# A change to a kernel

A Trainium2 kernel in raw Bass for eight cores. Each change is traced through the code before it is run; then its result is given, and at the end why.

## The inputs

From the reference program:

~~~python
kernel_name = 'mk_recurrent_d4_jaxref_1024_0c06dc'
~~~

The reference program's inputs, by name, type and shape, before any split over the cores:

~~~text
L0_attn_x: float32 [8, 2048, 1024]
L0_attn_W_in: float32 [1024, 4096]
L0_attn_conv_w: float32 [2048, 1, 4]
L0_attn_conv_b: float32 [2048]
L0_attn_W_x: float32 [2048, 96]
L0_attn_W_dt: float32 [64, 2048]
L0_attn_b_dt: float32 [2048]
L0_attn_A_log: float32 [2048, 16]
L0_attn_D: float32 [2048]
L0_attn_W_out: float32 [2048, 1024]
L0_ffn_U1: float32 [1024, 256]
L0_ffn_V1: float32 [256, 4096]
L0_ffn_b1: float32 [4096]
L0_ffn_U2: float32 [4096, 256]
L0_ffn_V2: float32 [256, 1024]
L0_ffn_b2: float32 [1024]
L1_attn_Wq_l: float32 [1024, 1024]
L1_attn_Wk_l: float32 [1024, 1024]
L1_attn_Wv_l: float32 [1024, 1024]
L1_attn_Wo_l: float32 [1024, 1024]
L1_attn_Wq_g: float32 [1024, 1024]
L1_attn_Wk_g: float32 [1024, 1024]
L1_attn_Wv_g: float32 [1024, 1024]
L1_attn_Wo_g: float32 [1024, 1024]
L1_ffn_Wr: float32 [8, 1024]
L1_ffn_We: float32 [8, 1024, 1024]
L2_attn_w_qkv: float32 [3072, 1024]
L2_attn_w_out: float32 [1024, 1024]
L2_ffn_gate_w: float32 [8, 1024]
L2_ffn_w1: float32 [8, 1024, 4096]
L2_ffn_w2: float32 [8, 4096, 1024]
L3_attn_wq: float32 [1024, 1024]
L3_attn_bq: float32 [1024]
L3_attn_wk: float32 [1024, 1024]
L3_attn_bk: float32 [1024]
L3_attn_wv: float32 [1024, 1024]
L3_attn_bv: float32 [1024]
L3_attn_wo: float32 [1024, 1024]
L3_attn_bo: float32 [1024]
L3_ffn_W_r: float32 [1024, 1024]
L3_ffn_W_k: float32 [1024, 1024]
L3_ffn_W_v: float32 [1024, 1024]
L3_ffn_mu_r: float32 [1024]
L3_ffn_mu_k: float32 [1024]
~~~

## The kernel

This version passes the check below. Parts that the changes do not touch are left out, as marked.

~~~python
import numpy as np
from contextlib import ExitStack, contextmanager
import concourse.bass as bass
import concourse.mybir as mybir
from concourse.bass_utils import run_bass_kernel_spmd
F32 = mybir.dt.float32
BF16 = mybir.dt.bfloat16
I32 = mybir.dt.int32
U32 = mybir.dt.uint32
AF = mybir.ActivationFunctionType
ALU = mybir.AluOpType
AX = mybir.AxisListType
D = 1024
T = 2048
# ... lines 15 to 17 left out
NH = 16
HD = 64
NTT = T // 128
class Prog:
# ... lines 22 to 29 left out
        self.seen = {e: {} for e in self.ENG}
# ... lines 31 to 37 left out
    def new_sem(self, name):
        if name not in self.names:
            self.names.add(name)
            self.scopes[-1].append(name)
        return name
# ... lines 43 to 85 left out
    def dma(self, eng, sem, out, in_, *after, slow=False):
        return self.start(eng, sem, lambda e: e.dma_start(
            out=out, in_=in_, allow_slow_non_contiguous=slow), *after)
# ... lines 89 to 97 left out
    def scatter(self, sem, dst_d, idx, in_, *after, last_row=None):
        skip = {} if last_row is None else {"bounds_check": last_row, "oob_is_err": False}
        return self.start("gpsimd", sem, lambda e: e.indirect_dma_start(
            dst_d, bass.IndirectOffsetOnAxis(ap=idx.bitcast(U32), axis=0), in_, None, **skip), *after)
# ... lines 102 to 108 left out
    def mm(self, out, lhsT, rhs, start, stop, *after, tok=False):
        return self.op("tensor", lambda e: e.matmul(out, lhsT, rhs, start=start, stop=stop),
                       *after, tok=tok)
    def tp(self, out, in_, ident, *after, tok=False):
        return self.op("tensor", lambda e: e.transpose(out, in_, ident), *after, tok=tok)
    def act(self, out, in_, func, *after, bias=0.0, scale=1.0):
        return self.op("scalar", lambda e: e.activation(
            out=out, in_=in_, func=func, bias=bias, scale=scale), *after)
# ... lines 117 to 122 left out
    def tt(self, eng, out, in0, in1, op, *after):
        return self.op(eng, lambda e: e.tensor_tensor(
            out=out, in0=in0, in1=in1, op=op), *after)
# ... lines 126 to 128 left out
    def cp(self, eng, out, in_, *after):
        if eng == "scalar":
            return self.act(out, in_, AF.Copy, *after)
        return self.op(eng, lambda e: e.tensor_copy(out=out, in_=in_), *after)
    def ms(self, eng, out, val, *after):
        return self.op(eng, lambda e: e.memset(out, val), *after)
    def rec(self, out, in_, *after):
        return self.op("vector", lambda e: e.reciprocal(out=out, in_=in_), *after)
class Ring:
    def __init__(self, bufs, sems=None):
        self.bufs = bufs
        self.sems = sems
        self.free = [[] for _ in bufs]
        self.i = -1
    def take(self):
        self.i = (self.i + 1) % len(self.bufs)
        return self.i, self.bufs[self.i], self.free[self.i]
    def done(self, i, *toks):
        self.free[i] = list(toks)
def build_program(active=(0, 1, 2, 3)):
    nc = bass.Bass("TRN2", target_bir_lowering=False)
    es = ExitStack()
    def din(name, shape, dtype=F32):
        return nc.dram_tensor(name, shape, dtype, kind="ExternalInput").ap()
    x_in = din("x", [T, D])
    W = {}
# ... lines 155 to 169 left out
    for nm in ("q_l", "k_l", "v_l", "o_l", "q_g", "k_g", "v_g", "o_g"):
# ... lines 171 to 178 left out
    for nm in ("q", "k", "v", "o"):
# ... lines 180 to 186 left out
    for nm, shape, dt in (("k_blk", [128, 128], F32), ("k_low", [128, 128], F32),
                          ("k_bits", [128, 32], I32), ("k_iota", [128, 512], F32),
                          ("k_tok", [128, NTT, 2], F32), ("k_sel2", [2, 2], F32),
                          ("k_selc", [8, 8, 128], F32), ("k_vmask", [128, D], F32),
                          ("k_ltri", [128, 128], F32), ("k_tokid", [128, NTT], I32)):
        W[nm] = din(nm, shape, dt)
    y_out = nc.dram_tensor("y", [T, D], F32, kind="ExternalOutput").ap()
    P = Prog(nc, es)
# ... lines 195 to 205 left out
    def sb(st, name, shape, dt):
        return st.enter_context(nc.sbuf_tensor(name, shape, dt))
    def ps(st, name, n, cols=512, dt=F32):
        return [st.enter_context(nc.psum_tensor(f"{name}{i}", [128, cols], dt))
                for i in range(n)]
    def ring(st, name, n, shape, dt, dma=False):
        bufs = [sb(st, f"{name}{i}", shape, dt) for i in range(n)]
        sems = [P.new_sem(f"{name}{i}") for i in range(n)] if dma else None
        return Ring(bufs, sems)
    def load(rg, eng, src, view=None, extra=()):
        i, buf, free = rg.take()
        dst = buf[:] if view is None else view(buf)
        return i, buf, P.dma(eng, rg.sems[i], dst, src, free, list(extra))
    def ln_tiles(st, tag, x_d, emit_tile, x_tok=()):
# ... lines 220 to 246 left out
        for tt in range(5):
            fetch(tt)
        for tt in range(NTT + 1):
# ... lines 250 to 253 left out
    def ln_transposed(tag, x_d, xnT, x_tok=(), xn_d=None):
        with P.phase() as st:
# ... lines 256 to 260 left out
            def emit_tile(tt, ob, a, release):
# ... lines 262 to 265 left out
                ev = P.cp("scalar", xnT[:, :, tt * 128:(tt + 1) * 128],
# ... lines 267 to 277 left out
    def build_wT(stage, pt, w_rows, dst, engs=("vector", "scalar"), first=()):
        toks = []
        for rb in range(8):
# ... lines 281 to 287 left out
            ev = P.cp(engs[rb % 2], dst[:, :, rb * 128:(rb + 1) * 128],
# ... lines 289 to 294 left out
    def col_load(eng, sem, dst, vec):
        return P.dma(eng, sem, dst, vec.rearrange("(k p) -> p k", p=128), slow=True)
    def norm_ctx(pC, last, cfree, cu, rc, bc, cb, rs_d, out_rows):
        i, cub, free = cu.take()
        a = P.cp("vector", cub[:], pC[0:65, :], last, free)
        cfree[:] = [a]
        r, rcb, rf = rc.take()
        t = P.dma("sync", rc.sems[r], rcb[:].rearrange("p (q k) -> p q k", q=1),
                  cub[64:65, :].rearrange("q (p k) -> q p k", k=8), a, rf)
        yield
        b_ = P.rec(rcb[:], rcb[:], t)
        t2 = P.dma("sync", P.new_sem(rc.sems[r] + "d"),
                   rs_d[r].rearrange("(p k) -> p k", k=8), rcb[:], b_)
        yield
        j, bcb, f2 = bc.take()
        t3 = P.dma("sync", bc.sems[j], bcb[:], bcast_rows(rs_d[r], 1024, 64), t2, f2)
        rc.done(r, t3)
        yield
        m, cbb, f3 = cb.take()
        o = P.tt("gpsimd", cbb[:], cub[0:64, :], bcb[:], ALU.mult, t3, f3)
        cu.done(i, o, t)
        bc.done(j, o)
# ... lines 317 to 322 stand in the diff
                gens.remove(g)
    def layer0_new(x_d, y_d):
        TC = 512
        g_d = nc.dram_tensor("l0_g", [T, D], BF16).ap()
        xc_d = nc.dram_tensor("l0_xc", [DI, T], BF16).ap()
        bc_d = nc.dram_tensor("l0_bc", [2 * DS, T], BF16).ap()
        win_v = W["l0_win"].rearrange("(k p) m -> p k m", p=128)
        with P.phase() as st0:
# ... lines 331 to 335 left out
            for j, nm in ((4, "l0_convb"), (5, "l0_bdt"), (6, "l0_d")):
                P.dma("sync", "l0c", cols[:, :, j:j + 1],
                      W[nm].rearrange("(k p one) -> p k one", p=128, one=1), slow=True)
# ... lines 339 to 364 left out
            with P.phase() as st:
# ... lines 366 to 400 left out
                def gate():
                    for nb in range(4):
                        c0 = nb * 512
# ... lines 404 to 444 left out
                        for t4 in range(4):
# ... lines 446 to 460 left out
                            w = P.dma("sync", gb.sems[gi], g_d[c0 + t4 * 128:c0 + (t4 + 1) * 128, :], gbb[:], a)
# ... lines 462 to 516 left out
                for nb in range(4):
# ... lines 518 to 526 left out
                    w = P.dma("sync", bcs.sems[i], bc_d[:, bs], bb[:], b_)
# ... lines 528 to 536 left out
            with P.phase() as st:
# ... lines 538 to 548 left out
                wo = sb(st, "l0wo", [128, 16, D], BF16)
# ... lines 550 to 569 left out
                cfree = [[] for _ in range(8)]
# ... lines 571 to 591 left out
                def prep(m):
# ... lines 593 to 599 left out
                    i, eb, ef = ea.take()
# ... lines 601 to 651 left out
                def carry_out():
                    c, p, hi, hb, t, a = carries.pop(0)
                    e_ = P.cp("scalar", hst[:, c, 2 * p:2 * p + 2], hb[:, :, TC - 1], t)
# ... lines 655 to 730 left out
                two = []
# ... lines 732 to 740 left out
                for m in range(NM):
# ... lines 742 to 747 left out
                    for p in range(8):
# ... lines 749 to 754 left out
                        hi, hb, hf = hR.take()
# ... lines 756 to 802 left out
    def layer1_new(x_d, y_d):
        NE, CAP, NS = 8, 769, 7
        SL = NS * 128
        xn_d = nc.dram_tensor("l1_xn", [T, D], BF16).ap()
        ctx_d = nc.dram_tensor("l1_ctx", [D, T], BF16).ap()
        tok_d = nc.dram_tensor("l1_tok", [NE * SL, 1], I32).ap()
        eo_d = nc.dram_tensor("l1_eo", [NE * CAP, D], BF16).ap()
        with P.phase() as st1:
            dsti = sb(st1, "l1_dst", [128, NTT, 2], I32)
            dstg = sb(st1, "l1_dsg", [128, NTT, 2], I32)
            wts = sb(st1, "l1_wts", [128, NTT, 2], F32)
            zi = sb(st1, "l1_zi", [128, NE * SL // 128], I32)
            gcb = sb(st1, "l1_gcb", [8, 2, D], BF16)
            selc = sb(st1, "l1_selc", [8, 8, 128], BF16)
            xnT = sb(st1, "l1_xnT", [128, 8, T], BF16)
            P.new_sem("l1z")
            a = P.ms("vector", zi[:], 0)
            P.new_sem("l1y")
# ... lines 821 to 827 stand in the diff
            phA = P.phase()
            stA = phA.__enter__()
            wr = sb(stA, "l1wr", [8, D], BF16)
            io8 = sb(stA, "l1io", [128, 8], F32)
            ltr = sb(stA, "l1ltr", [128, 128], F32)
            toki = sb(stA, "l1tk", [128, NTT], I32)
            wb3 = [sb(stA, f"l1w{n}", [128, 8, D], BF16) for n in "vqk"]
# ... lines 835 to 841 left out
            for n, nm in enumerate(("v", "q", "k")):
                P.new_sem(f"l1w{n}")
                tw3.append(P.dma("gpsimd", f"l1w{n}", wb3[n][:],
                                 W["l1_w" + nm + "_l"].rearrange("(k p) m -> p k m", p=128)))
# ... lines 846 to 848 left out
                    out=mT[:, 0, dc, :], in_=xnT[:, dc, :].rearrange("p (c t) -> p c t", c=8), axis=AX.X))
            with P.phase() as st:
                pS = Ring([st.enter_context(nc.psum_tensor(f"l1S{i}", [128, 1024], F32))
# ... lines 852 to 868 stand in the diff
                i8 = sb(st, "l1i8", [128, NTT, 8], U32)
                fi = sb(st, "l1fi", [128, NTT, 2], F32)
                oh = sb(st, "l1oh", [128, 2, NTT, 8], F32)
# ... lines 872 to 884 left out
                def route():
# ... lines 886 to 955 left out
                    b_ = P.stt(d1[:], d1[:], float(NE * NS), kp[:], ALU.mult, ALU.add, b_, a)
                    b_ = P.tt("vector", d1[:], d1[:], po[:], ALU.add, b_, c)
                    tds = P.cp("vector", dsti[:], d1[:], b_)
                    for tt in range(NTT):
                        for j in range(2):
                            P.scatter("l1s", tok_d, dsti[:, tt, j:j + 1], toki[:, tt:tt + 1],
                                      tds, tz0, tk_, last_row=NE * SL - 1)
                        yield
# ... lines 964 to 970 stand in the diff
                        for kk in range(8):
# ... lines 972 to 979 stand in the diff
                pair = {}
                def project(p):
                    iq, Qb, qfree = Qa.take()
                    ik, Kb, kfree = Ka.take()
                    tq, tk = [], []
                    for n, dst, dfree, tl_ in ((1, Qb, qfree, tq), (2, Kb, kfree, tk)):
                        for nb in range(4):
                            k, pb_, free = pP.take()
                            for kk in range(8):
                                last = P.mm(pb_[:], wb3[n][:, kk, p * 128:(p + 1) * 128],
                                            xnT[:, kk, nb * 512:(nb + 1) * 512],
                                            kk == 0, kk == 7, free, tw3[n], tok=(kk == 7))
                            a = P.cp("vector", dst[:, nb * 512:(nb + 1) * 512], pb_[:], last, dfree)
# ... lines 993 to 997 left out
                tiles = [(h, c2_) for h in range(NH) for c2_ in range(4)]
                ex = {}
                cfree = []
                def emit_S(n):
# ... lines 1002 to 1005 left out
                    for u in range(4):
                        ch, jt = c2_ * 2 + u // 2, u % 2
                        last = P.mm(pb_[:, u * 256:(u + 1) * 256],
                                    Kb[r0:r0 + 64, ch * 256 + jt * 128:ch * 256 + (jt + 1) * 128],
                                    Qb[r0:r0 + 64, ch * 256:(ch + 1) * 256],
                                    True, True, free, tq, tk, tok=(u == 3))
                    i, eb, efree = eR.take()
                    a = P.act(eb[:], pb_[:], AF.Exp, last, efree, scale=0.125)
                    pS.done(k, a)
                    ex[n] = (i, eb, a)
# ... lines 1016 to 1018 left out
                def emit_AV(n):
                    h, c2_ = tiles[n]
                    i, eb, t = ex.pop(n)
# ... lines 1022 to 1034 stand in the diff
                gen = None
                LAG = 2
                for n in range(len(tiles) + LAG):
                    if n < len(tiles):
# ... lines 1039 to 1049 left out
                    step_all(norms)
# ... lines 1051 to 1053 left out
                while norms:
                    step_all(norms)
                P.barrier()
# ... lines 1057 to 1072 stand in the diff
                sT = sb(st, "l1sT", [128, 8, 8], BF16)
                sTf = sb(st, "l1sTf", [128, 8, 8], F32)
                qT = sb(st, "l1gqT", [128, 8, 8], BF16)
# ... lines 1076 to 1089 left out
                gv_d = nc.dram_tensor("l1_gv", [8, D], BF16).ap()
# ... lines 1091 to 1097 left out
                def gather(n):
                    j, gb, gfree = xg.take()
                    gq.append((j, gb, P.gather(xg.sems[j], gb[:], xn_d, ti[:, n:n + 1], gfree, tti)))
                tq_ = []
                def turn():
# ... lines 1103 to 1109 left out
                    ev = P.cp("vector", xb_[:].rearrange("p k t -> p (k t)"), pb_[:], last, free)
                    pt.done(k, ev)
                    tq_.append((i, xb_, ev))
                NT_ = NE * NS
                for n in range(3):
                    gather(n)
                P.new_sem("l1m")
# ... lines 1117 to 1132 stand in the diff
                        yield
                    tm = P.ts("vector", mT[:].rearrange("p a k c -> p (a k c)"),
                              mT[:].rearrange("p a k c -> p (a k c)"), 1.0 / 256, None, ALU.mult, None, tm)
# ... lines 1136 to 1148 left out
                    yield from small(wo, mcb, lambda p_, l: P.tt("vector", sTf[:], p_, mT[:, 0], ALU.add, l, tm), two, tmc)
                    ts_ = out.pop()
                    tsb = P.cp("vector", sT[:], sTf[:], ts_)
# ... lines 1152 to 1220 left out
                    for hf in range(2):
                        k, pb_, free = pg.take()
                        for q4 in range(4):
                            kk = hf * 4 + q4
                            last = P.tp(pb_[0:8, q4 * 128:(q4 + 1) * 128], sTf[:, kk, :], identf[:],
                                        ts_, tid, free, tok=(q4 == 3))
# ... lines 1227 to 1229 left out
                        for kk in range(8):
                            last = P.mm(pb_[0:8, :], cgT[:, kk, :], wg[0][:, kk, hf * 512:(hf + 1) * 512],
# ... lines 1232 to 1235 left out
                        pg.done(k, t2)
                        hs = slice(hf * 512, (hf + 1) * 512)
                        a = P.cp("vector", gcb[:, 0, hs], gcf[:, hs], t2)
# ... lines 1239 to 1244 stand in the diff
                    e_, s7 = divmod(n, NS)
                    if s7 == 0:
                        wi, wb, tw = wq_.pop(0)
# ... lines 1248 to 1254 left out
                    for hf in range(2):
# ... lines 1256 to 1260 left out
                        ev = P.cp("scalar" if hf else "vector", ob[0:rows, hs], pb_[0:rows, :], last, of)
                        po_.done(k, ev)
                        if hf == 0:
                            ev0 = ev
                    xT.done(i, last)
                    next(sm_, None)
                    w = P.dma("sync", ob_.sems[q], eo_d[e_ * CAP + s7 * 128:e_ * CAP + s7 * 128 + rows, :],
# ... lines 1268 to 1276 left out
            with P.phase() as st:
# ... lines 1278 to 1285 left out
                def back(tt):
                    out = []
                    for j in range(2):
                        i, gb, free = rg.take()
                        out.append((i, gb, P.gather(rg.sems[i], gb[:], eo_d, dstg[:, tt, j:j + 1], free)))
# ... lines 1291 to 1331 left out
    def layer2_new(x_d, y_d):
        NE, KC = 8, 512
        xn_d = nc.dram_tensor("l2_xn", [T, D], BF16).ap()
        ctx_d = nc.dram_tensor("l2_ctx", [D, T], BF16).ap()
        o_d = nc.dram_tensor("l2_o", [T, D], F32).ap()
        tok_d = nc.dram_tensor("l2_tok", [NE * KC + NE * (T + 4), 2], I32).ap()
        with P.phase() as st2:
            lst = sb(st2, "l2_lst", [128, NE * 4, 2], I32)
            idx_i = sb(st2, "l2_idx", [128, NE * 4], I32)
            gat = sb(st2, "l2_gat", [128, NE * 4], F32)
# ... lines 1342 to 1348 stand in the diff
                    "(k p) f -> p k f", p=128)[:, :, fc * 512:(fc + 1) * 512])
                w1q.append((i, b_, t))
            zt = P.ms("gpsimd", zer[:], 0.0)
            P.new_sem("l2z")
            phA = P.phase()
            stA = phA.__enter__()
            xnT = sb(stA, "l2_xnT", [128, 8, T], BF16)
            stage = ring(stA, "l2sg", 4, [128, D], BF16, dma=True)
            gw = sb(stA, "l2gw", [8, D], BF16)
            P.new_sem("l2c")
            tg = P.dma("gpsimd", "l2c", gw[:], W["l2_gw"])
            first = [load(stage, "gpsimd", W["l2_wqkv"][2 * D + 128 * rb:2 * D + 128 * rb + 128, :])
                     for rb in range(4)]
# ... lines 1362 to 1369 stand in the diff
                out=tri[:], in_=tri[:], pattern=[[1, 128]], compare_op=ALU.is_ge,
                fill=0.0, channel_multiplier=-1), ta)
            identf = sb(stA, "l2_idf", [128, 128], F32)
            ta = P.ms("vector", identf[:], 1.0)
# ... lines 1374 to 1376 left out
            probs = sb(stA, "l2_probs", [128, NTT, 8], F32)
            with P.phase() as st:
                pt = Ring(ps(st, "l2pt", 2, 1024, BF16))
                pm = Ring(ps(st, "l2pm", 4))
                pl = Ring(ps(st, "l2pl", 2))
# ... lines 1382 to 1384 left out
                nm = sb(st, "l2nm", [128, NTT], F32)
# ... lines 1386 to 1400 left out
                a = P.op("vector", lambda e: e.reduce_max(out=nm[:], in_=lgp, axis=AX.X), last)
                a = P.tt("vector", lg[:], lgp, nm[:].unsqueeze(2).to_broadcast([128, NTT, 8]),
                         ALU.subtract, a)
                pl.done(k, a)
                a = P.act(lg[:], lg[:], AF.Exp, a)
# ... lines 1406 to 1409 left out
                for tt in range(NTT):
                    for hf in range(2):
                        k, pb_, free = pm.take()
                        for kk in range(8):
# ... lines 1414 to 1421 stand in the diff
                pS = Ring([st.enter_context(nc.psum_tensor(f"l2S{i}", [128, 1024], F32))
                           for i in range(2)])
                pC = st.enter_context(nc.psum_tensor("l2C", [128, 1024], F32))
                pP = Ring(ps(st, "l2P", 2))
                wt = ring(st, "l2wt", 3, [128, 8, 128], BF16)
# ... lines 1427 to 1438 stand in the diff
                bits = sb(st, "l2bits", [128, 32], I32)
                cand = sb(st, "l2cand", [128, 1], I32)
                tmp = sb(st, "l2tmp", [128, 1], I32)
# ... lines 1442 to 1451 left out
                rf = sb(st, "l2rf", [128, 3, NTT, 8], F32)
                dst = sb(st, "l2dst", [128, NTT, 8], I32)
                pay = sb(st, "l2pay", [128, NTT, 8, 2], I32)
# ... lines 1455 to 1462 stand in the diff
                P.dma("sync", "l2d", io8[:], W["k_iota"][:, 0:8])
                tc_ = P.dma("sync", "l2d", toki[:], W["k_tokid"])
                def route():
# ... lines 1466 to 1472 left out
                    P.ms("vector", on[:], 1.0)
                    a = P.ms("vector", cand[:], 0)
# ... lines 1475 to 1531 left out
                    b_ = P.ts("vector", rf[:, 1], rank[:], 0.0, None, ALU.max, None, trk)
                    b_ = P.cp("vector", dst[:], rf[:, 1], b_)
                    c = P.ts("vector", ri[:, 0], dst[:], 127, None, ALU.bitwise_and, None, b_)
                    d = P.ts("vector", ri[:, 1], dst[:], 7, None, ALU.logical_shift_right, None, b_)
                    yield
                    c = P.cp("vector", rf[:, 1], ri[:, 0], c, d)
                    d = P.cp("vector", rf[:, 2], ri[:, 1], d)
                    c = P.stt(rf[:, 1], rf[:, 1], 32.0, rf[:, 2], ALU.mult, ALU.add, c, d)
                    d = P.cp("vector", dst[:, :, 0:1], toki[:].unsqueeze(2), tc_, b_)
                    d = P.cp("vector", rf[:, 2], dst[:, :, 0:1].to_broadcast([128, NTT, 8]), c, d)
                    d = P.stt(rf[:, 2], io8[:].unsqueeze(1).to_broadcast([128, NTT, 8]), float(T), rf[:, 2],
                              ALU.mult, ALU.add, d)
                    d = P.stt(rf[:, 2], rf[:, 2], float(NE * KC), rf[:, 0], ALU.add, ALU.mult, d, a)
                    a = P.tt("vector", rf[:, 1], rf[:, 1], rf[:, 2], ALU.add, c, d)
                    a = P.stt(rf[:, 1], io8[:].unsqueeze(1).to_broadcast([128, NTT, 8]), 4.0, rf[:, 1],
                              ALU.mult, ALU.add, a, tc_)
                    tds = P.cp("vector", dst[:], rf[:, 1], a)
                    P.cp("vector", pay[:, :, :, 0], toki[:].unsqueeze(2).to_broadcast([128, NTT, 8]), tc_)
                    tpy = P.cp("vector", pay[:].bitcast(F32)[:, :, :, 1], probs[:], tpr)
# ... lines 1551 to 1562 stand in the diff
                def project(p):
                    iq, Qb, qfree = Qa.take()
                    ik, Kb, kfree = Ka.take()
                    tq, tk = [], []
                    for off, dst, dfree, tl_ in ((0, Qb, qfree, tq), (D, Kb, kfree, tk)):
# ... lines 1568 to 1576 left out
                        ev = P.cp("vector", wtb[:].rearrange("p k m -> p (k m)"), pv, last, wfree)
                        pP.done(k, ev)
                        yield
                        for nb in range(4):
# ... lines 1581 to 1592 left out
                def build_wo():
                    for rb in range(8):
# ... lines 1595 to 1603 left out
                        ev = P.cp("vector", wo[:, :, rb * 128:(rb + 1) * 128],
# ... lines 1605 to 1610 left out
                cfree = []
                def emit_S(n):
                    h, ih, jt = tiles[n]
                    iq, Qb, tq, ik, Kb, tk = pair[h // 2]
                    r0 = (h % 2) * 64
                    c0 = max(0, jt * 128 - ih * 1024)
                    k, pb_, free = pS.take()
                    last = None
                    for b2 in range(2):
                        lo, hi = max(c0, b2 * 512), b2 * 512 + 512
                        if lo >= hi:
                            continue
                        last = P.mm(pb_[:, lo:hi], Kb[r0:r0 + 64, jt * 128:(jt + 1) * 128],
                                    Qb[r0:r0 + 64, ih * 1024 + lo:ih * 1024 + hi],
                                    True, True, free, tq, tk, tok=(b2 == 1))
                    i, eb, efree = eR.take()
                    a = P.act(eb[:, c0:1024], pb_[:, c0:1024], AF.Exp, last, efree, scale=0.125)
                    pS.done(k, a)
                    if jt * 128 >= ih * 1024:
                        a = P.tt("vector", eb[:, c0:c0 + 128], eb[:, c0:c0 + 128], tri[:],
                                 ALU.mult, a, ttri)
                    ex[n] = (i, eb, a, c0)
                    if h % 2 == 1 and ih == 1 and jt == 15:
                        Qa.done(iq, last)
                        Ka.done(ik, last)
                def emit_AV(n):
                    h, ih, jt = tiles[n]
                    i, eb, t, c0 = ex.pop(n)
                    for b2 in range(2):
# ... lines 1640 to 1651 stand in the diff
                gen = None
                rt_ = route()
                LAG = 3
                for n in range(len(tiles) + LAG):
                    if n < len(tiles):
                        h, ih, jt = tiles[n]
                        if h % 2 == 0 and ih == 0 and jt == 0:
                            if gen is not None:
                                for _ in gen:
# ... lines 1661 to 1668 stand in the diff
                    if n >= LAG:
                        emit_AV(n - LAG)
                    step_all(norms)
                for _ in rt_:
                    pass
                while norms:
                    step_all(norms)
                P.barrier()
            phA.__exit__(None, None, None)
            with P.phase() as st:
                pt = Ring(ps(st, "l2xt", 1, 1024, BF16))
                ph = Ring(ps(st, "l2xh", 3))
                po = Ring(ps(st, "l2xo", 4))
                xg = ring(st, "l2xg", 4, [128, D], BF16, dma=True)
                xT = ring(st, "l2xgT", 2, [128, 8, KC], BF16)
                w2 = ring(st, "l2w2", 6, [128, 8, 512], BF16, dma=True)
                hT = sb(st, "l2hT", [128, 32, KC], BF16)
                hfree = []
                ou = ring(st, "l2ou", 6, [128, D], F32, dma=True)
                eb = {}
                def gather(ex):
                    i, xb_, free = xT.take()
                    toks = []
                    for b4 in range(4):
                        j, gb, gfree = xg.take()
                        c = ex * 4 + b4
                        toks.append((j, gb, P.gather(xg.sems[j], gb[:], xn_d, idx_i[:, c:c + 1], gfree)))
                    eb[ex] = (i, xb_, free, toks)
                def turn(ex):
                    i, xb_, free, toks = eb[ex]
                    out = []
                    for b4, (j, gb, tl) in enumerate(toks):
# ... lines 1701 to 1705 left out
                        ev = P.cp("vector", xb_[:, :, b4 * 128:(b4 + 1) * 128],
                                  pb_[:].rearrange("p (k t) -> p k t", k=8), last, free)
                        pt.done(k, ev)
                        out.append(ev)
                    eb[ex] = (i, xb_, out)
                w2q = []
                def load2(ex, hf, fc):
                    i, b_, t = load(w2, "gpsimd", W["l2_w2"][ex].rearrange(
                        "(f p) d -> p f d", p=128)[:, fc * 8:(fc + 1) * 8, hf * 512:(hf + 1) * 512])
# ... lines 1715 to 1720 stand in the diff
                for ex in range(NE):
                    i, xb_, tx = eb.pop(ex)
                    hts = []
                    for fc in range(8):
                        wi, wb, tw = w1q.pop(0)
                        for f4 in range(4):
# ... lines 1727 to 1730 left out
                            a = P.act(hT[:, fc * 4 + f4, :], pb_[:], AF.Gelu, last, hfree)
                            ph.done(k, a)
                            hts.append(a)
                        w1.done(wi, last)
                        n1g = ex * 8 + fc + 6
                        if n1g < NE * 8:
                            load1(n1g // 8, n1g % 8)
                    xT.done(i, last)
                    if ex + 1 < NE:
# ... lines 1740 to 1743 left out
                    for hf in range(2):
                        chunks = []
                        for pr_ in range(2):
# ... lines 1747 to 1764 left out
                            for u in range(2):
# ... lines 1766 to 1772 left out
                                if hf == 1:
                                    prev = list(sc_t) if b4 == 0 else []
                                    c = ex * 4 + b4
                                    w = P.scatter_add(ou.sems[oi], o_d, idx_i[:, c:c + 1], ob[:], a, prev)
# ... lines 1777 to 1784 left out
            with P.phase() as st:
                pm = Ring(ps(st, "l2om", 6))
                cT = sb(st, "l2cT", [128, 8, T], BF16)
                ctk = []
                for nb in range(4):
                    P.new_sem(f"l2ct{nb}")
# ... lines 1791 to 1825 left out
    def layer3_new(x_d, y_d):
        g_d = nc.dram_tensor("l3_g", [T, D], BF16).ap()
        ctx_d = nc.dram_tensor("l3_ctx", [D, T], BF16).ap()
        with P.phase() as st3:
            xnT = sb(st3, "l3_xnT", [128, 8, T], BF16)
            ln_transposed("l3", x_d, xnT)
            V = sb(st3, "l3_V", [128, NTT, NH, 65], BF16)
# ... lines 1833 to 1837 left out
            ones1 = P.ms("gpsimd", V[:, :, :, 64:65].rearrange("p a b c -> p (a b c)"), 1.0)
            with P.phase() as st:
# ... lines 1840 to 1856 left out
                for tt in range(NTT):
                    for hf in range(2):
# ... lines 1859 to 1863 left out
                        ev = P.tt("vector", V[:, tt, hf * 8:hf * 8 + 8, 0:64],
# ... lines 1865 to 1883 left out
                for nb in range(4):
                    c0 = nb * 512
# ... lines 1886 to 1920 left out
                    for t4 in range(4):
                        tt = nb * 4 + t4
                        gi, gb, gfree = g2.take()
                        for hf in range(2):
# ... lines 1925 to 1938 left out
                            j, ob, f3 = o2.take()
# ... lines 1940 to 1950 left out
            wo = xnT[:, 0:4, :].rearrange("p a (b t) -> p (a b) t", b=2)
            to = []
            with P.phase() as st:
                pS = Ring([st.enter_context(nc.psum_tensor(f"l3S{i}", [128, 1024], F32))
                           for i in range(2)])
                pC = st.enter_context(nc.psum_tensor("l3C", [128, 1024], F32))
# ... lines 1957 to 1967 left out
                cu = ring(st, "l3cu", 2, [65, 1024], F32)
                rc = ring(st, "l3rc", 2, [128, 8], F32, dma=True)
                rs_d = nc.dram_tensor("l3_rs", [2, 1024], F32).ap()
                norms = []
                bc = ring(st, "l3bc", 1, [64, 1024], F32, dma=True)
                cb = ring(st, "l3cb", 2, [64, 1024], BF16, dma=True)
# ... lines 1974 to 1982 left out
                def project(pr):
# ... lines 1984 to 2023 left out
                    for u in range(2):
# ... lines 2025 to 2048 left out
                        for v in range(2):
                            rg, n, dst, dfree = bufs[u][v]
                            for l_ in range(2):
                                row = 64 + 2 * v + l_
                                w_ = P.dma("sync", rg.sems[n], dst[row:row + 1, :].rearrange("q (j p) -> q j p", p=128),
# ... lines 2054 to 2162 left out
            with P.phase() as st:
# ... lines 2164 to 2169 left out
                for nb in range(4):
                    P.new_sem(f"l3ct{nb}")
# ... lines 2172 to 2237 left out
    same = p[:, None] // 16 == p[None, :] // 16
# ... lines 2239 to 2259 left out
    for core in range(8):
# ... lines 2261 to 2268 left out
~~~

## The check

Each version is built for the chip and then run in the instruction-level simulator with its race detector on. The run must end, and the outputs must be finite and agree with the reference within bounds. A version can fail by a data race, a semaphore race, a deadlock, NaN or inf, wrong values, a read of memory that it has not written, or a refusal by the build. The simulator fills memory that was never written with NaN and refuses most reads of bytes that still belong to an earlier tile. The race detector takes semaphore waits and drains, with what follows from them, as order. Queue order serves between TensorE's matmuls and transposes, except in the row-tile case below; on another engine it does not order a compute instruction's write after an earlier compute instruction's read, whatever the distance. It also counts as data races, when nothing orders them, two engines on one PSUM bank and 32-partition quadrant, reads included; two matmuls from different row tiles of one tiling mode into one bank and quadrant; and two Pool instructions in which different Q7 cores both read or both write the same 16 partitions, the cores being counted from each operand's start partition. A wait on an engine's compute instruction covers its earlier compute instructions. Most reads of SBUF or PSUM bytes last written under another tensor's name are refused, padding included.

## Change 1, to the kernel above

~~~diff
--- before.py
+++ after.py
@@ -317,6 +317,27 @@
         yield
         w = P.dma("sync", cb.sems[m], out_rows, cbb[:], o)
         cb.done(m, w)
+    def v_cols(V, jt, h):
+        return V[:, jt, h // 2, h % 2 * 64:h % 2 * 64 + 128]
+    def v_store(V, tt, hf):
+        return V[:, tt, hf * 4:hf * 4 + 4, :].rearrange("p a (b c) -> p a b c", b=3)[:, :, 0:3:2, :]
+    def norm_act(pC, h, last, cfree, cu, rr, cb, out_rows):
+        c0 = h % 2 * 64
+        i, cub, free = cu.take()
+        a = P.cp("vector", cub[:], pC[:], last, free)
+        cfree[:] = [a]
+        yield
+        j, rb, rf = rr.take()
+        b_ = P.act(rb[c0:c0 + 64, :], cub[64 - c0:128 - c0, :], AF.Ln, a, rf)
+        b_ = P.act(rb[c0:c0 + 64, :], rb[c0:c0 + 64, :], AF.Exp, b_, scale=-1.0)
+        yield
+        m, cbb, f3 = cb.take()
+        o = P.tt("gpsimd", cbb[c0:c0 + 64, :], cub[c0:c0 + 64, :], rb[c0:c0 + 64, :], ALU.mult, b_, f3)
+        cu.done(i, o)
+        rr.done(j, o)
+        yield
+        w = P.dma("sync", cb.sems[m], out_rows, cbb[c0:c0 + 64, :], o)
+        cb.done(m, w)
     def step_all(gens):
         for g in list(gens):
             if next(g, "end") == "end":
@@ -821,7 +842,7 @@
             tz0 = P.dma("sync", "l1z", tok_d.rearrange("(p k) o -> p (k o)", p=128), zi[:], a)
             tz = P.dma("gpsimd", "l1y", selc[:], W["k_selc"])
             mT = sb(st1, "l1_mT", [128, 2, 8, 8], F32)
-            we = ring(st1, "l1we", 2, [128, 8, D], BF16, dma=True)
+            we = ring(st1, "l1we", 1, [128, 8, D], BF16, dma=True)
             wq_ = []
             def load_we(e_):
                 wq_.append(load(we, "gpsimd", W["l1_we"][e_].rearrange("(k p) m -> p k m", p=128)))
@@ -852,17 +873,15 @@
                            for i in range(2)])
                 pC = st.enter_context(nc.psum_tensor("l1C", [128, 1024], F32))
                 pP = Ring(ps(st, "l1P", 2))
-                V = sb(st, "l1_V", [128, NTT, NH, 65], BF16)
+                V = sb(st, "l1_V", [128, NTT, 8, 192], BF16)
                 Qa = ring(st, "l1Q", 2, [128, T], BF16)
                 Ka = ring(st, "l1K", 2, [128, T], BF16)
                 eR = ring(st, "l1e", 3, [128, 1024], BF16)
                 norms = []
-                cu = ring(st, "l1cu_", 3, [65, 1024], F32)
-                rc = ring(st, "l1rc", 3, [128, 8], F32, dma=True)
-                bc = ring(st, "l1bc", 2, [64, 1024], F32, dma=True)
-                cb = ring(st, "l1cb", 2, [64, 1024], BF16, dma=True)
-                rs_d = nc.dram_tensor("l1_rs", [3, 1024], F32).ap()
-                ones1 = P.ms("gpsimd", V[:, :, :, 64:65].rearrange("p a b c -> p (a b c)"), 1.0)
+                cu = ring(st, "l1cu_", 3, [128, 1024], F32)
+                rr = ring(st, "l1rr", 2, [128, 1024], F32)
+                cb = ring(st, "l1cb", 2, [128, 1024], BF16, dma=True)
+                ones1 = P.ms("gpsimd", V[:, :, :, 64:128], 1.0)
                 wrT = sb(st, "l1wrT", [128, 8, 8], BF16)
                 lg = sb(st, "l1lg", [128, NTT, 8], F32)
                 v8 = sb(st, "l1v8", [128, NTT, 8], F32)
@@ -964,7 +983,6 @@
                 rt_ = route()
                 next(rt_)
                 load_we(0)
-                load_we(1)
                 for tt in range(NTT):
                     for hf in range(2):
                         k, pb_, free = pP.take()
@@ -972,8 +990,8 @@
                             last = P.mm(pb_[:], xnT[:, kk, tt * 128:(tt + 1) * 128],
                                         wb3[0][:, kk, hf * 512:(hf + 1) * 512], kk == 0, kk == 7,
                                         free, tw3[0], tok=(kk == 7))
-                        ev = P.cp("scalar", V[:, tt, hf * 8:hf * 8 + 8, 0:64],
-                                  pb_[:].rearrange("p (h e) -> p h e", h=8), last)
+                        ev = P.cp("scalar", v_store(V, tt, hf),
+                                  pb_[:].rearrange("p (a b c) -> p a b c", a=4, b=2), last)
                         pP.done(k, ev)
                         next(rt_, None)
                 tv = ev
@@ -1022,13 +1040,13 @@
                     o = (c2_ % 2) * 512
                     for u in range(4):
                         ch, jt = c2_ * 2 + u // 2, u % 2
-                        last = P.mm(pC[0:65, o + (u // 2) * 256:o + (u // 2 + 1) * 256],
-                                    V[:, ch * 2 + jt, h, :], eb[:, u * 256:(u + 1) * 256],
+                        last = P.mm(pC[:, o + (u // 2) * 256:o + (u // 2 + 1) * 256],
+                                    v_cols(V, ch * 2 + jt, h), eb[:, u * 256:(u + 1) * 256],
                                     jt == 0, jt == 1, t, ones1, tv,
                                     cfree if c2_ % 2 == 0 else None, tok=(u == 3))
                     eR.done(i, last)
                     if c2_ % 2 == 1:
-                        norms.append(norm_ctx(pC, last, cfree, cu, rc, bc, cb, rs_d, ctx_d[
+                        norms.append(norm_act(pC, h, last, cfree, cu, rr, cb, ctx_d[
                             64 * h:64 * h + 64, (c2_ // 2) * 1024:(c2_ // 2 + 1) * 1024]))
                 for _ in project(0):
                     pass
@@ -1057,16 +1075,14 @@
             phA.__exit__(None, None, None)
             cT = sb(st1, "l1_cT", [128, 8, T], BF16)
             wo = sb(st1, "l1_wo", [128, 8, D], BF16)
-            P.new_sem("l1wo")
-            two = P.dma("gpsimd", "l1wo", wo[:], W["l1_wo_l"].rearrange("(k p) m -> p k m", p=128))
             ctk = []
-            for nb in range(4):
-                P.new_sem(f"l1ct{nb}")
-                ctk.append(P.dma("sync", f"l1ct{nb}", cT[:, :, nb * 512:(nb + 1) * 512],
-                                 ctx_d.rearrange("(k p) t -> p k t", p=128)[:, :, nb * 512:(nb + 1) * 512]))
+            two = []
             with P.phase() as st:
                 pt = Ring(ps(st, "l1xt", 2, 1024, BF16))
                 po_ = Ring(ps(st, "l1xo", 4))
+                more = ring(st, "l1wf", 1, [128, 8, D], BF16, dma=True)
+                we = Ring(we.bufs + more.bufs, we.sems + more.sems)
+                we.i = 0
                 pg = Ring(ps(st, "l1pg", 2))
                 wg = [sb(st, f"l1g{n}", [128, 8, D], BF16) for n in "qkv"]
                 mcb = sb(st, "l1mcb", [128, 8, 8], BF16)
@@ -1117,16 +1133,26 @@
                 P.new_sem("l1go")
                 tmk = P.dma("gpsimd", "l1m", msk[:], W["k_vmask"])
                 twg = []
-                for n, nm in enumerate(("q", "k", "v")):
+                P.new_sem("l1wo")
+                for n in range(4):
+                    P.new_sem(f"l1ct{n}")
                     P.new_sem(f"l1g{n}")
-                    twg.append(P.dma("gpsimd", f"l1g{n}", wg[n][:],
-                                     W["l1_w" + nm + "_g"].rearrange("(k p) m -> p k m", p=128)))
                 a = P.ms("vector", identf[:], 1.0)
                 tid = P.op("gpsimd", lambda e: e.affine_select(
                     out=identf[:], in_=identf[:], pattern=[[-1, 128]], compare_op=ALU.is_equal,
                     fill=0.0, channel_multiplier=1), a)
                 tgcs = []
                 def summaries():
+                    for nb in range(4):
+                        ctk.append(P.dma("sync", f"l1ct{nb}", cT[:, :, nb * 512:(nb + 1) * 512],
+                                         ctx_d.rearrange("(k p) t -> p k t", p=128)[:, :, nb * 512:(nb + 1) * 512]))
+                        yield
+                    two.append(P.dma("gpsimd", "l1wo", wo[:], W["l1_wo_l"].rearrange("(k p) m -> p k m", p=128)))
+                    yield
+                    for n, nm in enumerate(("q", "k", "v")):
+                        twg.append(P.dma("gpsimd", f"l1g{n}", wg[n][:],
+                                         W["l1_w" + nm + "_g"].rearrange("(k p) m -> p k m", p=128)))
+                        yield
                     for dc in range(8):
                         tm = P.op("vector", lambda e, dc=dc: e.reduce_sum(
                             out=mT[:, 1, dc, :], in_=cT[:, dc, :].rearrange("p (c t) -> p c t", c=8), axis=AX.X), ctk)
@@ -1239,6 +1265,7 @@
                         tgc = P.tt("vector", gcb[:, 1, hs], gcf[:, hs], gcb[:, 0, hs], ALU.subtract, a)
                         yield
                     tgcs.append(tgc)
+                load_we(1)
                 sm_ = summaries()
                 turn()
                 for n in range(NT_):
@@ -1342,7 +1369,7 @@
             zer = sb(st2, "l2_zero", [128, D], F32)
             wo = sb(st2, "l2wo", [128, 8, D], BF16)
             to = []
-            w1 = ring(st2, "l2w1", 6, [128, 8, 512], BF16, dma=True)
+            w1 = ring(st2, "l2w1", 4, [128, 8, 512], BF16, dma=True)
             w1q = []
             def load1(ex, fc):
                 i, b_, t = load(w1, "gpsimd", W["l2_w1"][ex].rearrange(
@@ -1362,8 +1389,8 @@
             ln_transposed("l2", x_d, xnT, xn_d=xn_d)
             for tt in range(NTT):
                 oz = P.dma("sync", "l2z", o_d[tt * 128:(tt + 1) * 128, :], zer[:], zt)
-            V = sb(stA, "l2_V", [128, NTT, NH, 65], BF16)
-            ones1 = P.ms("gpsimd", V[:, :, :, 64:65].rearrange("p a b c -> p (a b c)"), 1.0)
+            V = sb(stA, "l2_V", [128, NTT, 8, 192], BF16)
+            ones1 = P.ms("gpsimd", V[:, :, :, 64:128], 1.0)
             tri = sb(stA, "l2_tri", [128, 128], BF16)
             ta = P.ms("vector", tri[:], 1.0)
             ttri = P.op("gpsimd", lambda e: e.affine_select(
@@ -1414,8 +1441,9 @@
                             last = P.mm(pb_[:], xnT[:, kk, tt * 128:(tt + 1) * 128],
                                         wv[:, kk, hf * 512:(hf + 1) * 512], kk == 0, kk == 7,
                                         free, tV[hf * 4:hf * 4 + 4], tok=(kk == 7))
-                        ev = P.cp("vector" if hf else "scalar", V[:, tt, hf * 8:hf * 8 + 8, 0:64],
-                                  pb_[:].rearrange("p (h e) -> p h e", h=8), last)
+                        ev = P.cp("vector" if hf else "scalar",
+                                  v_store(V, tt, hf),
+                                  pb_[:].rearrange("p (a b c) -> p a b c", a=4, b=2), last)
                         pm.done(k, ev)
                 P.barrier()
             with P.phase() as st:
@@ -1427,12 +1455,10 @@
                 Qa = ring(st, "l2Q", 2, [128, T], BF16)
                 Ka = ring(st, "l2K", 2, [128, T], BF16)
                 eR = ring(st, "l2e", 6, [128, 1024], BF16)
-                cu = ring(st, "l2cu", 2, [65, 1024], F32)
-                rc = ring(st, "l2rc", 2, [128, 8], F32, dma=True)
-                rs_d = nc.dram_tensor("l2_rs", [2, 1024], F32).ap()
+                cu = ring(st, "l2cu", 2, [128, 1024], F32)
                 norms = []
-                bc = ring(st, "l2bc", 2, [64, 1024], F32, dma=True)
-                cb = ring(st, "l2cb", 2, [64, 1024], BF16, dma=True)
+                rr = ring(st, "l2rr", 2, [128, 1024], F32)
+                cb = ring(st, "l2cb", 2, [128, 1024], BF16, dma=True)
                 pe_ = sb(st, "l2pe", [128, 128], F32)
                 blk = sb(st, "l2blk", [128, 128], F32)
                 low = sb(st, "l2low", [128, 128], F32)
@@ -1455,8 +1481,7 @@
                 io8 = sb(st, "l2io", [128, 8], F32)
                 toki = sb(st, "l2tk", [128, NTT], I32)
                 P.new_sem("l2d")
-                for e_ in range(8):
-                    P.new_sem(f"l2s{e_}")
+                P.new_sem("l2s")
                 P.dma("sync", "l2d", blk[:], W["k_blk"])
                 P.dma("sync", "l2d", low[:], W["k_low"])
                 P.dma("sync", "l2d", bits[:], W["k_bits"])
@@ -1551,12 +1576,12 @@
                     ts_ = []
                     for tt in range(NTT):
                         for e_ in range(NE):
-                            ts_.append(P.scatter(f"l2s{e_}", tok_d, dst[:, tt, e_:e_ + 1], pay[:, tt, e_, :],
-                                                 tds, tpy, ts_[-8:-7]))
+                            ts_.append(P.scatter("l2s", tok_d, dst[:, tt, e_:e_ + 1], pay[:, tt, e_, :],
+                                                 tds, tpy))
                             yield
                     P.new_sem("l2li")
                     t = P.dma("sync", "l2li", lst[:].rearrange("p s v -> p (s v)"),
-                              tok_d[0:NE * KC, :].rearrange("(p s) v -> p (s v)", p=128), ts_[-8:])
+                              tok_d[0:NE * KC, :].rearrange("(p s) v -> p (s v)", p=128), ts_[-1])
                     P.cp("vector", idx_i[:], lst[:, :, 0], t)
                     P.cp("vector", gat[:], lst[:].bitcast(F32)[:, :, 1], t)
                 pair = {}
@@ -1640,12 +1665,12 @@
                         lo, hi = max(c0, b2 * 512), b2 * 512 + 512
                         if lo >= hi:
                             continue
-                        last = P.mm(pC[0:65, lo:hi], V[:, jt, h, :], eb[:, lo:hi],
+                        last = P.mm(pC[:, lo:hi], v_cols(V, jt, h), eb[:, lo:hi],
                                     jt == 0, jt == 8 * ih + 3 + 4 * b2, t, ones1,
                                     cfree if jt == 0 else None, tok=(b2 == 1))
                     eR.done(i, last)
                     if jt == 8 * ih + 7:
-                        norms.append(norm_ctx(pC, last, cfree, cu, rc, bc, cb, rs_d,
+                        norms.append(norm_act(pC, h, last, cfree, cu, rr, cb,
                                               ctx_d[64 * h:64 * h + 64, ih * 1024:(ih + 1) * 1024]))
                 for _ in project(0):
                     pass
@@ -1661,8 +1686,8 @@
                                     pass
                             gen = project(h // 2 + 1) if h // 2 + 1 < 8 else build_wo()
                         emit_S(n)
-                        if 200 <= n < 206:
-                            load1(0, n - 200)
+                        if 300 <= n < 304:
+                            load1(0, n - 300)
                         if gen is not None and next(gen, "end") == "end":
                             gen = None
                         next(rt_, None)
@@ -1715,6 +1740,11 @@
                     w2q.append((i, b_, t))
                 sc_t = []
                 gather(0)
+                more = ring(st, "l2wm", 2, [128, 8, 512], BF16, dma=True)
+                w1 = Ring(w1.bufs + more.bufs, w1.sems + more.sems)
+                w1.i = 3
+                for fc in (4, 5):
+                    load1(0, fc)
                 for c in range(6):
                     load2(0, c // 4, c % 4)
                 turn(0)
~~~

### Trace

1. Hunks in order.
- H1: adds `v_cols`, `v_store`, `norm_act` (Ln and Exp on ScalarE, multiply on Pool, no `rs_d`).
- H2, H4: `we` has one slot in phase A; `load_we(1)` leaves phase A.
- H3, H5, H6: layer 1 `V` becomes [128, 16, 8, 192]; `cu`, `rr`, `cb` have 128 partitions; the AV matmul writes all of `pC`.
- H7 to H9: `we` gains `l1wf0`; the loads of `cT`, `wo`, `wg` move into `summaries()`; `load_we(1)` stands before it.
- H10, H16, H17: `w1` has four slots, six in the expert phase; early loads at n = 300..303.
- H11 to H13, H15: the same `V` and normalisation change in layer 2.
- H14: eight semaphores `l2s{e_}` become one `l2s`; the chain `ts_[-8:-7]` is dropped.

2. Layout of `V`. `v_store` with `b=3` and `0:3:2` names columns 0:64 and 128:192 of pairs `hf*4..hf*4+3`; the source `(a b c)`, a=4, b=2, gives head `hf*8 + 2a + b`. For hf = 1, a = 3, b = 1, head 15 lands in pair 7, columns 128:192. `ones1` fills 64:128, so all 192 columns have a writer. `v_cols` for h = 0 takes 0:128, giving context on partitions 0..63 and sums on 64..127; h = 15 takes 64:192, the reverse. With c0 = 0, `norm_act` reads sums at `cub[64:128]`; with c0 = 64 at `cub[0:64]`. Both match, and exp(-ln s) is 1/s.

3. Operands of `norm_act`. The Ln reads from partition 64 - c0 and writes from c0, both quadrant starts; the Trainium skill does not say whether ScalarE may shift partitions this way. The Pool multiply has `cbb`, `cub` and `rb` all at `c0:c0 + 64`, in SBUF. In `cu.done(i, o)`, `o` waits on the Exp, which waits on the Ln that read `cub`, so one token frees both readers.

4. Pool cores. The check counts Q7 cores from each operand's start partition. For an even head, core 0 reads `cub` partitions 0..15; for an odd head, core 0 reads 64..79. Can two unordered multiplies touch the same partitions through different cores? A slot written at c0 = 0 is read on 0..63 only, at c0 = 64 on 64..127 only, so partition 64 + k is always served by core k/16. Reuse of a slot also passes through `free`, `rf` and `f3`. No conflict arises.

5. Ring order. Layer 1 starts a norm every second tile; `step_all` advances it once per n. A norm started at n takes `cu` at n, `rr` at n+1, `cb` at n+2, and calls `cb.done` at n+3. With two `cb` slots the same slot is next taken at n+6; `rr`, freed at n+2, is retaken at n+5; `cu`, three slots, at n+6. `cfree[:] = [a]` is set in the first step, before the next `emit_AV`. Layer 2 spaces norms 8 or 16 tiles apart. Every `take` follows its `done`.

6. PSUM. `pC` is read by VectorE alone, after `last`; its next first matmul carries `cfree`. In layer 1, u = 2 has `start` true in the bank of u = 0, 1, whose group is already complete; the Trainium skill, PSUM — Partial Sum Buffer, states that such a flag clears bits and leaves data. The copy reads all 128 partitions, each now written by the matmuls.

7. Scatter destinations in layer 2. For an unselected token the row gains `rf[:, 0] * (e*T + tok + NE*KC)` plus `4e` and a rank term; `tok_d` has `NE * (T + 4)` spare rows. Are rows unique across the 128 unchained scatters? Selected rows are `(rank & 127)*32 + (rank >> 7) + 4e`, distinct per expert and rank. For unselected rows the clamp `ALU.max` with 0.0 gives a zero rank term if the rank is negative, and then e*(T+4) + tok + 4096 is distinct. The lines forming `rank` and `rf[:, 0]` are left out. Layer 1 already issues unchained scatters into one `tok_d` on `l1s`, each to computed rows, which shows the form builds but does not prove uniqueness here.

8. Semaphore `l2s`. The 128 scatters each add 16; the reader waits on `ts_[-1]`, value 2048. The Trainium skill, DMA: Bandwidth & Descriptors, warns that with a shared semaphore an intermediate count can be met by other transfers. 2048 is the full total and no printed line waits on a lower value, so only all 128 completions meet it.

9. Ring `we`. `load_we(0)` takes slot 0. After `we.i = 0`, `load_we(1)` takes slot 1, `l1wf0`, with an empty free list; expert 0 releases slot 0 by index in the new ring. `l1wf0` reuses freed phase A bytes; the `P.barrier()` before `phA.__exit__` separates them, and the DMA writes the tensor before any read.

10. Moved loads. `ctk`, `two`, `twg` are filled in the first eight steps of `summaries()`; `reduce_sum` on `cT` and `small(wo, ...)` come later in that generator. `wg[0]` is read there too. Does the generator still finish? It gains eight yields against `NT_` = 56 calls of `next(sm_, None)`; the drain after the loop is left out. `l1g3` is declared and unused.

11. Ring `w1`. Layer 2 has 16 × (8 + 16) = 384 tiles, so n = 300..303 occur and fill slots 0..3. With `w1.i = 3`, fc 4 and 5 take slots 4 and 5. After fc = 0, `w1.done(0)` precedes `load1` of n1g = 6, which takes slot 0; the last, n1g = 63, takes slot 3, freed by chunk 57. Order in `w1q` is kept.

12. Space per partition. Layer 1: `V` grows from 33280 to 49152 bytes (+15872); `rr` 8192 replaces `bc` 8192; `we` shrinks by 16384; `rc` drops. The net is slightly negative. Layer 2 is the same, `w1` giving 16384. The later phases regain their old slot counts. No growth results.

13. Values. The sums are positive, so Ln is finite. The Trainium skill, ScalarE: Activation LUTs, gives exp an error of a few hundred ULP, far under bf16 rounding of `cbb`.

14. Weighing. No fault is certain from the printed lines. The open points are uniqueness of unselected rows in step 7, the partition shift in step 3 and the generator drain in step 10. The riskiest new access is the read of `tok_d` after unchained scatters, closed by `ts_[-1]` at the full count. The version is expected to pass, with a data race on `tok_d` as the likeliest alternative.

Verdict before the run: it passes the check (chance of passing: 70 in 100).

### Result

The version failed with a data race.

~~~text
RaceCondition: Serialization hazard (Pool instruction with Q7 core 4 reading SBUF partitions 64-79 then Pool instruction with Q7 core 0 reading SBUF partitions 64-79): the earlier instruction completes at semaphore $114 >= 544 and engine Pool has only waited for $114 >= 32 when the current instruction issues; two Q7 cores both reading, or both writing, the same 16 SBUF partitions at the same time can corrupt data and hang the Pool engine (seen on trn2 hardware). Make the Pool engine wait for the earlier instruction's completion before it issues the current one.
Earlier instruction:
I-48105 :  PL DMACopy out=[dt.int32@l1_tok_set:[[1, 7168], [1, 1]]] in=[dt.int32@l1tk_set+15:[[16, 128], [1, 1]], dt.uint32@l1_dst_set+31:[[32, 128], [1, 1]], R[Pool_val_7167_48103]] queue=qPoolDynamic mode=Copy oob_is_err=False cce_op=AluOpType.bypass single_packet=False ant_dge_precooked=False  update:S[s_l0f2]+=16
Current instruction:
I-48112 :  PL TensorTensor out=[dt.bfloat16@l1cb0_set+65536:[[1024, 64], [1, 1024]]] in=[dt.float32@l1cu_2_set+65536:[[1024, 64], [1, 1024]], dt.float32@l1rr0_set+65536:[[1024, 64], [1, 1024]]] op=AluOpType.mult  update:S[s_po]++1
~~~

## Trying a fix

Semaphore `$114`, both its counts and the in-order set `dt.uint32@l1_dst_set+31` belong to the earlier instruction: the layer 1 `P.scatter` for tt = 15, j = 1. It starts at partition 0, so core 4 reads partitions 64-79. The current instruction is the multiply in `norm_act` for h = 1: `l1cu_2` and `l1rr0` are the third norm's slots, c0 = 64, so core 0 reads 64-79. Its tokens `b_` and `f3` carry no scatter completion. Step 4 compared multiplies only with each other. The offset operands on "gpsimd" set it off; the old multiply started at 0. Layer 2 interleaves its 128 scatters with the same multiply, so waits would be needed in both directions. Moving the multiply to VectorE removes the differing cores in both layers.

~~~diff
--- before.py
+++ after.py
@@ -333,5 +333,5 @@
         yield
         m, cbb, f3 = cb.take()
-        o = P.tt("gpsimd", cbb[c0:c0 + 64, :], cub[c0:c0 + 64, :], rb[c0:c0 + 64, :], ALU.mult, b_, f3)
+        o = P.tt("vector", cbb[c0:c0 + 64, :], cub[c0:c0 + 64, :], rb[c0:c0 + 64, :], ALU.mult, b_, f3)
         cu.done(i, o)
         rr.done(j, o)
~~~

No printed Pool compute instruction then starts at partition 64, so scatters and normalisation share no Pool cores. VectorE reads both inputs from one start partition, after `b_`; `o` still frees `cu` and `rr`, and the store still waits on it. Each wait names an instruction emitted earlier, so no cycle arises, and space is unchanged. The remaining risk is a hidden second fault: the unchained layer 2 scatters on `l2s`, the moved loads, or the ring extensions. Chance of passing: 77 in 100.

The patched version passed the check.

The run confirms that with the multiply on VectorE the reported pair is gone and nothing behind it fails; it was not run on a chip. It cures the fault, giving up the multiply's place on Pool beside VectorE's copies. Waits between scatters and multiplies on Pool could serve instead. In the try, only 544 of the two counts belongs to the earlier instruction: 32 is what engine Pool had waited for. `dt.uint32@l1_dst_set+31` is the scatter's offset operand, not an "in-order set".

## Why change 1 failed

The rule is in the statement of the check and in the message: two unordered Pool instructions may not both read, or both write, the same 16 partitions through different Q7 cores, counted from each operand's start partition, whatever the tensors. Before the change, `norm_ctx` started every operand of its Pool multiply at partition 0, so its cores matched the scatter's.

On trn2, such a meeting has been seen to corrupt data and hang the engine; whether it occurs depends on timing.

The trace in hindsight. Step 4 stated the right rule, then asked only "Can two unordered multiplies touch the same partitions through different cores?" and closed with "No conflict arises." The rule goes by partitions, not by tensors, and `Prog.scatter` also starts on `"gpsimd"`. Step 7 mentioned the scatters only for their destination rows.

Step 4's "partition 64 + k is always served by core k/16" is right among the multiplies, whichever slot they use, but "always" is false: the scatters serve partition 64 + k through core 4 + k/16. The counts of steps 5, 11 and 12 hold, and so does step 8's sum of 128 × 16 = 2048. As the value waited for, 2048 holds only if the semaphore starts at 0, which the printed lines do not show; in the message the 32 layer 1 scatters add 512, yet the last one completes at 544. Step 1 counts the two hunks of the semaphore change as one: the diff has 18 hunks, so its H14 is hunks 14 and 15, and its H15 to H17 are hunks 16 to 18. Step 14 put the risk in the wrong place: it called the read of `tok_d` after unchained scatters "the riskiest new access", while the fault was the Pool multiply that step 4 had cleared. The open points of step 14 (`tok_d` rows, partition shift, generator drain) stand unchanged in the patched version, and the check raised nothing on them there.

To carry over. When a change moves the start partition of a Pool instruction's operand, compare its core-to-partition count, reads with reads and writes with writes, with every Pool instruction that can be in flight, indirect DMAs on other tensors included. Where the cores differ on the same 16 partitions, look for a wait between the two.
